# A change to a kernel

A Trainium2 kernel in raw Bass. Each change is traced through the code before it is run; then its result is given, and at the end why.

## The inputs

From the reference program:

~~~python
kernel_name = 'mk_perceiver_d2_seqx_r4_5b85a5'
~~~

The reference program's inputs, by name, type and shape:

~~~text
x: float32 [64, 64, 256]
ctx_1024: float32 [64, 256, 256]
mask_BxS2_ik0: int32 [64, 256]
L0_xattn_Wq: float32 [256, 256]
L0_xattn_bq: float32 [256]
L0_xattn_Wk: float32 [256, 256]
L0_xattn_bk: float32 [256]
L0_xattn_Wv: float32 [256, 256]
L0_xattn_bv: float32 [256]
L0_xattn_Wo: float32 [256, 256]
L0_xattn_bo: float32 [256]
L0_attn_context: float32 [2, 512, 192]
L0_attn_Wq: float32 [256, 1024]
L0_attn_Wk: float32 [192, 1024]
L0_attn_Wv: float32 [192, 1024]
L0_attn_Wout: float32 [1024, 256]
L0_attn_bout: float32 [256]
L0_ffn_ew: float32 [6, 3]
L0_ffn_act_w: float32 [6]
L0_ffn_We: float32 [20, 256, 256]
L0_ffn_be: float32 [20, 256]
L0_ffn_Wq: float32 [6, 256, 256]
L0_ffn_Wk: float32 [6, 256, 256]
L0_ffn_Wv: float32 [6, 256, 256]
L0_ffn_Wo: float32 [6, 256, 256]
L0_ffn_ln_g: float32 [256]
L0_ffn_ln_b: float32 [256]
L1_attn_A: float32 [16]
L1_attn_W_b: float32 [16, 256]
L1_attn_b_b: float32 [16]
L1_attn_W_c: float32 [256, 16]
L1_attn_b_c: float32 [256]
L1_attn_D: float32 [256]
L1_attn_W_t: float32 [1, 256]
L1_attn_b_t: float32 [1]
L1_attn_W_o: float32 [256, 256]
L1_attn_b_o: float32 [256]
L1_ffn_W_fc: float32 [1024, 256]
L1_ffn_b_fc: float32 [1024]
L1_ffn_A_fc: float32 [16, 256]
L1_ffn_B_fc: float32 [1024, 16]
L1_ffn_W_proj: float32 [256, 1024]
L1_ffn_b_proj: float32 [256]
L1_ffn_A_proj: float32 [16, 1024]
L1_ffn_B_proj: float32 [256, 16]
~~~

## The kernel

This version passes the check below. Parts that the changes do not touch are left out, as marked.

~~~python
from contextlib import ExitStack
import concourse.bass as bass
from concourse import mybir
F32 = mybir.dt.float32
I32 = mybir.dt.int32
ALU = mybir.AluOpType
ACT = mybir.ActivationFunctionType
AX = mybir.AxisListType
RMAX = bass.bass_isa.ReduceOp.max
P = 128
B, S, D = 64, 64, 256
TOK = B * S
CTX = 256
DH = D // P
# ... lines 15 to 19 left out
def rows(start, size):
    return bass.ds(start, size)
class Memory:
    def __init__(self, nc, ctx, stage):
        self.nc, self.ctx, self.stage = nc, ctx, stage
        self.sems = []
    def sb(self, name, shape, dt=F32):
        return self.ctx.enter_context(self.nc.sbuf_tensor(f"{self.stage}_{name}", shape, dt))
    def ps(self, name, shape):
        return self.ctx.enter_context(self.nc.psum_tensor(f"{self.stage}_{name}", shape, F32))
    def sem(self, name):
        self.sems.append(self.nc.alloc_semaphore(f"{self.stage}_{name}"))
        return self.sems[-1]
    def block(self):
        self.ctx.callback(self.clear)
        return self.ctx.enter_context(self.nc.Block())
    def clear(self):
        self.nc.clear_and_free_semaphores(self.sems)
        self.nc.all_engine_barrier()
# ... lines 39 to 54 left out
class BlockNorm:
    def __init__(self, mem, const, bank_pair, name="", eps="eps"):
        self.ident, self.mhalf, self.eps = const["ident"], const["mhalf"], const[eps]
# ... lines 58 to 71 left out
    def vector_stats(self, dve, n, x):
        for s in range(SUB):
            ins = dve.bn_stats(self.stats[:, s, :], x[:, s, :])
# ... lines 75 to 77 left out
        for s in range(SUB):
            ins = dve.bn_aggr(self.mean_var[:, s, :], self.stats[:, s, :])
# ... lines 80 to 85 left out
    def vector_apply(self, dve, n, x, has_last, xn=None):
# ... lines 87 to 90 left out
        for s in range(SUB):
            ins = dve.tensor_scalar(xn[:, s, :], x[:, s, :], self.mean_var[:, s, 0:1], self.rstd[:, s:s + 1],
# ... lines 93 to 116 left out
class FfnWeights:
# ... lines 118 to 120 left out
    HI, LO = 0, 1
    NAMES = ("fc", "proj")
    def __init__(self, mem, const, W_fc, b_fc, A_fc, B_fc, W_proj, b_proj, A_proj, B_proj):
        F32R = mybir.dt.float32r
        self.ident = const["ident"]
        self.sources = (W_fc, b_fc, A_fc, B_fc, W_proj, b_proj, A_proj, B_proj)
        F, R = W_fc.shape[0], A_fc.shape[0]
        FT = F // P
# ... lines 129 to 135 left out
        self.wT = {"fc": mem.sb("wT_fc", [P, DH, F]), "proj": mem.sb("wT_proj", [P, FT, D])}
# ... lines 137 to 142 left out
        self.scale = mem.sb("scale", [P, 2])
        self.inv_scale = mem.sb("inv_scale", [P, 2])
        self.w_split = {"fc": mem.sb("ws_fc", [P, 2, DH, F], F32R), "proj": mem.sb("ws_proj", [P, 2, FT, D], F32R)}
        self.w_loaded = {name: mem.sem(f"w_loaded_{name}") for name in self.NAMES}
# ... lines 147 to 168 left out
    def all_turns(self):
        FT, wq, wT = self.FT, self.wq, self.wT
# ... lines 171 to 180 left out
    def lora_products(self, name):
        wT, lora_a, lora_bT, w_split = self.wT, self.lora_a, self.lora_bT, self.w_split
# ... lines 183 to 192 left out
    def load(self, sp):
        W_fc, b_fc, A_fc, B_fc, W_proj, b_proj, A_proj, B_proj = self.sources
        sp.dma_start(self.w["fc"][:, :, :], W_fc.rearrange("(t p) i -> p t i", p=P)).then_inc(self.w_loaded["fc"], 16)
        sp.dma_start(self.w["proj"][:, :, :], W_proj.rearrange("(t p) i -> p t i", p=P)).then_inc(self.w_loaded["proj"], 16)
# ... lines 197 to 205 left out
    def vector_max(self, dve, m):
        name = self.NAMES[m]
        dve.wait_ge(self.w_loaded[name], 16)
# ... lines 209 to 212 left out
    def vector_spread_max(self, dve, bank):
# ... lines 214 to 216 left out
        dve.tensor_scalar(self.max_row[:, :], self.all_max[:, :].to_broadcast([2, P]), 1.0, None, ALU.mult).then_inc(self.max_spread, 1)
# ... lines 218 to 220 left out
    def vector_quantise(self, dve, bank, m):
        one, steps = slice(m, m + 1), m * 4 + 1
        src, q = self.flat(self.w[self.NAMES[m]]), self.flat(self.wq[self.NAMES[m]])
        if m == 0:
            dve.wait_ge(self.max_shared, 1)
            dve.tensor_scalar(self.scale[:, :], bank[:, P:P + 2], 1.0 / self.QMAX, None, ALU.mult).then_inc(self.quant_step, 1)
        dve.wait_ge(self.quant_step, 1)
        dve.reciprocal(self.inv_scale[:, one], self.scale[:, one]).then_inc(self.quant_step, 1)
        dve.wait_ge(self.quant_step, steps + 1)
        dve.tensor_scalar(q, src, self.inv_scale[:, one], self.MAGIC, ALU.mult, ALU.add).then_inc(self.quant_step, 1)
        dve.wait_ge(self.quant_step, steps + 2)
        dve.tensor_scalar(q, q, -self.MAGIC, -self.QMAX - 1.0, ALU.add, ALU.max).then_inc(self.quant_step, 1)
        dve.wait_ge(self.quant_step, steps + 3)
        dve.tensor_scalar(q, q, self.QMAX, self.scale[:, one], ALU.min, ALU.mult).then_inc(self.quant_step, 1)
    def vector_straight_through(self, dve, m):
# ... lines 236 to 239 left out
        dve.tensor_tensor(q, src, q, ALU.add).then_inc(self.quant_done, 1)
# ... lines 241 to 262 left out
    def scalar_copy(self, act, banks, first, end):
        for n in range(first, end):
# ... lines 265 to 267 left out
            act.activation(dst, bank[0:dst.shape[0], 0:dst.shape[1]], ACT.Copy).then_inc(self.prep_copied, 1)
# ... lines 269 to 274 left out
    def vector_merge(self, dve, banks, first, end):
        for n in range(first, end):
# ... lines 277 to 279 left out
            dve.scalar_tensor_tensor(out, bank[:, 0:out.shape[1]], self.LORA, out, ALU.mult, ALU.add).then_inc(self.weights_ready, 1)
    def scalar_hi(self, act, first, end):
        for n in range(first, end):
            out, _, _, split = self.products[n]
            act.wait_ge(self.weights_ready, n + 1)
            act.activation(split[self.HI], out, ACT.Copy).then_inc(self.w_hi, 1)
# ... lines 286 to 290 left out
class WideFront:
    def __init__(self, mem, context, W_q, W_k, W_v, W_out, b_out):
        self.context, self.W_q, self.W_k, self.W_v, self.W_out, self.b_out = context, W_q, W_k, W_v, W_out, b_out
# ... lines 294 to 299 left out
        self.W_LOADS = 4 * 16
# ... lines 301 to 311 left out
        self.w_loaded = [mem.sem(f"w_loaded{i}") for i in range(2)]
        self.w_v_loaded = mem.sem("w_v_loaded")
    def weights(self, sp, pair, par):
        col = rows((pair * 2 + par) * self.DIM, self.DIM)
        for at, w in ((0, self.W_k), (1, self.W_v)):
            sp.dma_start(self.w_kv[:, par, at, :, :], w[:, col].rearrange("(t p) i -> p t i", p=self.CP)).then_inc(self.w_loaded[par], 16)
        sp.dma_start(self.w_qo[:, par, 0:D].rearrange("p (t i) -> p t i", i=self.DIM),
                     self.W_q[:, col].rearrange("(t p) i -> p t i", p=P)).then_inc(self.w_loaded[par], 16)
        sp.dma_start(self.w_qo[:, par, D:2 * D], self.W_out[col, :]).then_inc(self.w_loaded[par], 16)
    def load(self, sp):
        sp.dma_start(self.c_sb, self.context.rearrange("b m c -> (b m) c").rearrange("(t p) c -> p t c", p=P)).then_inc(self.c_loaded, 16)
        self.weights(sp, 0, 0)
# ... lines 324 to 330 stand in the diff
    KT = CTX // P
    UNITS = TOK // P
    STEPS = PAIRS
    PER_BATCH = STEPS // 2
    ROW, ROWS = 4, 2 * DIM
    GROUPS = 2 * DH
    SCALE = DIM ** -0.5
    SHUT = 1e20 * SCALE
    HI, LO = 0, 1
    PASSES = ((HI, HI), (HI, LO), (LO, HI))
    F32R = mybir.dt.float32r
    ident, mhalf = const["ident"], const["mhalf"]
    x_all = front.x_all
    score = [mem.ps(f"score{i}", [P, 512]) for i in range(ROW)]
# ... lines 345 to 359 stand in the diff
    pool_cell = mem.sb("pool_cell", [P, 4])
    mean_var = mem.sb("mean_var", [P, 2])
# ... lines 362 to 366 left out
    ctxT = mem.sb("ctxT", [P, 2, DH, 2 * CTX], F32R)
    qT = mem.sb("qT", [P, 2, DH, 2, S], F32R)
    q_diag = mem.sb("q_diag", [P, 2, 2, DH, 2, 2, S], F32R)
    kT = mem.sb("kT", [P, 2, 2, DH, 2 * CTX], F32R)
    v = mem.sb("v", [P, 2, 2 * KT, D])
    prob = mem.sb("prob", [P, 2, PAIRS, CTX])
    row_min = mem.sb("row_min", [P, 2, PAIRS])
    row_sum = mem.sb("row_sum", [P, 2, PAIRS])
    inv_sum = mem.sb("inv_sum", [P, 2, PAIRS])
    probT = mem.sb("probT", [P, PER_BATCH, 2, KT, P])
# ... lines 377 to 384 stand in the diff
    x_loaded = [mem.sem(f"x_loaded{i}") for i in range(2)]
    ctx_loaded = [mem.sem(f"ctx_loaded{i}") for i in range(2)]
# ... lines 387 to 391 left out
    centred = mem.sem("centred")
    xn_ready = mem.sem("xn_ready")
# ... lines 394 to 399 stand in the diff
    q_spread = mem.sem("q_spread")
    k_hi = mem.sem("k_hi")
    k_ready = mem.sem("k_ready")
    k_copied = mem.sem("k_copied")
    v_ready = mem.sem("v_ready")
    v_copied = mem.sem("v_copied")
# ... lines 406 to 415 left out
    prep_step = mem.sem("prep_step")
    y_mm = mem.sem("y_mm")
# ... lines 418 to 424 stand in the diff
        body(1, 1, False, False)
        with eng.Fori(1, UNITS // 2 - 1) as i:
# ... lines 427 to 430 left out
    def x_of(u):
        return x_all[:, rows(u, 1), :].rearrange("p s d -> p (s d)")
    def later(u):
        return not isinstance(u, int) or u >= 2
    def positive(u):
        return not isinstance(u, int) or u >= 1
    def has_second(u):
        return not isinstance(u, int) or u + 2 < UNITS
    def loads(u, k):
# ... lines 440 to 456 stand in the diff
                .then_inc(mask_loaded[k], 16)
        units(sp, load)
        front.load(sp)
    @block.gpsimd
    def _(pool):
# ... lines 462 to 468 left out
        def inverse_std(u):
            pool.wait_ge(var_ready, u + 1)
            pool.tensor_tensor(var_eps[:, :], mean_var[:, 1:2], const["eps"][:, 0:1], ALU.add).then_inc(eps_added, 1)
            pool.wait_ge(eps_added, u + 1)
# ... lines 473 to 479 stand in the diff
            pool.tensor_tensor(xn[:, :], xn[:, :], rstd[:, :].to_broadcast([P, D]), ALU.mult).then_inc(xn_ready, 1)
        def read_mask(u, k, b):
            if b == 0:
                pool.wait_ge(mask_loaded[k], loads(u, k))
# ... lines 484 to 492 stand in the diff
            pool.wait_ge(q_hi if part == HI else q_copied, u + 1)
            pool.tensor_tensor(q_diag[:, k, part].rearrange("p h b o q -> p (h b) o q"),
                               qT[:, part].bitcast(F32).rearrange("p h b q -> p (h b) q").unsqueeze(2).to_broadcast([P, 2 * DH, 2, S]),
                               parity[:, :].unsqueeze(1).unsqueeze(3).to_broadcast([P, 2 * DH, 2, S]), ALU.mult).then_inc(q_spread, 1)
        def scale_probs(u, t):
# ... lines 498 to 500 left out
            pool.tensor_tensor(prob[:, b, two, :], prob[:, b, two, :], inv_sum[:, b, two].unsqueeze(2).to_broadcast([P, 2, CTX]), ALU.mult)\
                .then_inc(prob_scaled, 1)
        def add_bias(u, k):
            pool.wait_ge(xn_ready, u + 1)
            pool.tensor_tensor(x_of(u), x_of(u), out_bias[:, :], ALU.add).then_inc(bias_added, 1)
        def body(u, k, first, last):
            scale_probs(u, 1)
            if not last:
                read_mask(u + 1, 1 - k, 0)
            scale_probs(u, 2)
# ... lines 511 to 522 stand in the diff
                normalise(u + 2, k)
            scale_probs(u, 7)
            if not last:
# ... lines 526 to 533 left out
        for part in (HI, LO):
            spread(0, 0, part)
        pool.wait_ge(w_loaded, 16 * W_LOADS)
# ... lines 537 to 539 left out
        scale_probs(0, 0)
        units(pool, body)
    @block.tensor
# ... lines 543 to 555 stand in the diff
                pe.wait_ge(v_copied, v_ * 2 - 1)
# ... lines 557 to 581 stand in the diff
                    mm = pe.matmul(ring[oh][:, :], w_kv[:, 0, a, ih, oh * P:(oh + 1) * P], ctxT[:, b, ih, :],
                                   start=(i == 0 and ih == 0), stop=(i == 2 and ih == DH - 1))
            mm.then_inc(k_ready, 1)
        def project_v(v_, b, behind_output):
            pe.wait_ge(k_copied, v_ * 2 + 2)
            if behind_output is not None:
                pe.wait_ge(y_ready, behind_output)
            dst = ring[1 - b]
            for t in range(KT):
                for i, (part_c, part_w) in enumerate(PASSES):
                    for ih in range(DH):
                        mm = pe.matmul(dst[:, t * D:(t + 1) * D], ctxT[:, part_c, ih, (b * KT + t) * P:(b * KT + t + 1) * P],
                                       w_kv[:, 1, part_w, ih, :], start=(i == 0 and ih == 0), stop=(i == 2 and ih == DH - 1))
            mm.then_inc(v_ready, 1)
# ... lines 596 to 614 left out
        def turn_probs(u, t):
            g = u * STEPS + t
            b, s = t // PER_BATCH, t % PER_BATCH
            pe.wait_ge(prob_scaled, g + 1)
            if t > 0 or positive(u):
                pe.wait_ge(turn_copied, g)
            for i in range(2):
                for kt in range(KT):
                    mm = pe.transpose(turn[:, (i * KT + kt) * P:(i * KT + kt + 1) * P], prob[:, b, s * 2 + i, kt * P:(kt + 1) * P], ident[:, :])
            mm.then_inc(turn_ready, 1)
        def attend(u, k, j):
            b, hf = j // DH, j % DH
            pe.wait_ge(turn_copied, u * STEPS + 2 * j + 2)
            if j == 0:
                pe.wait_ge(v_copied, u * 2 + 2)
            if hf == 0 and (b == 1 or positive(u)):
                pe.wait_ge(o_picked, u * 4 + b * 2)
            for kt in range(KT):
                for r in range(ROW):
                    p = hf * ROW + r
                    mm = pe.matmul(heads[r * ROWS:(r + 1) * ROWS, hf * P:(hf + 1) * P], v[:, k, b * KT + kt, p * ROWS:(p + 1) * ROWS],
                                   probT[:, p // 2, p % 2, kt, :], start=(kt == 0), stop=(kt == KT - 1))
            mm.then_inc(heads_ready, 1)
        def body(u, k, first, last):
            nxt = None if last else u + 1
            turn_probs(u, 0)
# ... lines 641 to 666 stand in the diff
            attend(u, k, 2)
            if not last:
                project_v(nxt, 0, None)
            turn_probs(u, 7)
            if not last:
                project_v(nxt, 1, None if first else u)
# ... lines 673 to 680 stand in the diff
            mm = pe.matmul(heads[:, 0:D], oT[:, 0, ih, :], wT[:, O, ih, :], start=(ih == 0), stop=(ih == DH - 1))
        mm.then_inc(y_mm, 1)
        pe.wait_ge(w_lo, 1)
        project_k(0, 0)
        project_k(0, 1)
# ... lines 686 to 689 left out
        units(pe, body)
        attend(UNITS - 1, 1, GROUPS - 1)
        pe.wait_ge(y_ready, UNITS - 1)
# ... lines 693 to 714 stand in the diff
                act.wait_ge(q_spread, v_ * 2)
            for oh in range(DH):
                ins = act.activation(qT[:, HI, oh].rearrange("p b q -> p (b q)"), ring[1][:, oh * P:(oh + 1) * P], ACT.Identity, bias=bias[:, Q, oh:oh + 1])
            ins.then_inc(q_hi, 1)
        def copy_k(v_, k, oh):
            act.wait_ge(k_ready, v_ * 2 + oh + 1)
            act.activation(kT[:, k, HI, oh, :], ring[oh][:, :], ACT.Identity, bias=bias[:, K, oh:oh + 1]).then_inc(k_hi, 1)
        def copy_v(v_, k, b):
            act.wait_ge(v_ready, v_ * 2 + b + 1)
            act.activation(v[:, k, b * KT:(b + 1) * KT, :].rearrange("p t d -> p (t d)"), ring[1 - b][:, :], ACT.Copy).then_inc(v_copied, 1)
        def exp(u, t):
            b, s = t // PER_BATCH, t % PER_BATCH
            act.wait_ge(min_found, u * STEPS + t + 1)
            for i in range(2):
                p = s * 2 + i
                ins = act.activation(prob[:, b, p, :], prob[:, b, p, :], ACT.Exp, bias=row_min[:, b, p:p + 1], scale=-1.0,
                                     accum_out=row_sum[:, b, p:p + 1])
            ins.then_inc(exp_done, 1)
        def copy_turned(u, t):
            act.wait_ge(turn_ready, u * STEPS + t + 1)
            if t >= PER_BATCH or positive(u):
                act.wait_ge(heads_ready, u * GROUPS + t // 2 - 1)
# ... lines 737 to 758 stand in the diff
                exp(u + 1, 1)
                copy_v(u + 1, 1 - k, 0)
            copy_turned(u, 7)
            if not last:
                exp(u + 1, 2)
                copy_v(u + 1, 1 - k, 1)
# ... lines 765 to 773 stand in the diff
        exp(0, 0)
        copy_v(0, 0, 0)
        exp(0, 1)
        copy_v(0, 0, 1)
        copy_x(1)
        exp(0, 2)
        exp(0, 3)
        units(act, body)
    @block.vector
    def _(dve):
        def ln_stats(u, k):
            dve.wait_ge(x_loaded[k], loads(u, k))
            dve.bn_stats(stats[:, :], x_of(u)).then_inc(stats_ready, 1)
# ... lines 787 to 791 left out
        def find_min(u, k, t):
            g = u * STEPS + t
            b, s = t // PER_BATCH, t % PER_BATCH
            if s == 0:
                if b == 0:
                    dve.wait_ge(shut_ready, u + 1)
                if positive(u):
                    dve.wait_ge(turn_ready, (u - 1) * STEPS + (b + 1) * PER_BATCH)
                dve.wait_ge(score_ready, u * 2 + b + 1)
                dve.memset(score_cell[:, :], 0.0)
# ... lines 802 to 808 stand in the diff
            dve.wait_ge(turn_ready, u * STEPS + t + 1)
            if t >= PER_BATCH or positive(u):
                dve.wait_ge(heads_ready, u * GROUPS + t // 2 - 1)
            dve.tensor_copy(probT[:, t % PER_BATCH].rearrange("p i k q -> p (i k q)"), turn[:, :]).then_inc(turn_copied, 1)
        def low(dst, src, hi):
            return dve.tensor_tensor(dst, src, hi.bitcast(F32), ALU.subtract)
        def low_biased(dst, src, b, hi):
            return dve.scalar_tensor_tensor(dst, src, b, hi.bitcast(F32), ALU.add, ALU.subtract)
        def q_lo(v_):
            dve.wait_ge(q_hi, v_ + 1)
            for oh in range(DH):
                lo, hi = (qT[:, part, oh].rearrange("p b q -> p (b q)") for part in (LO, HI))
                ins = low_biased(lo, ring[1][:, oh * P:(oh + 1) * P], bias[:, Q, oh:oh + 1], hi)
            ins.then_inc(q_copied, 1)
# ... lines 823 to 831 stand in the diff
                dve.wait_ge(y_mm, u)
            src = heads[:, 0:DH * P].rearrange("p (w o q) -> p w o q", o=2, q=S)
            dst = oT[:, k, :, b * S:(b + 1) * S]
            dve.tensor_scalar(dst, src[:, :, 0, :], parity[:, 0:1], None, ALU.mult).then_inc(o_picked, 1)
            dve.wait_ge(o_picked, u * 4 + b * 2 + 1)
            dve.scalar_tensor_tensor(dst, src[:, :, 1, :], parity[:, 1:2], dst, ALU.mult, ALU.add).then_inc(o_picked, 1)
# ... lines 838 to 842 left out
        def finish(u, k):
            dve.wait_ge(bias_added, u + 1)
            dve.wait_ge(y_mm, u + 2)
            dve.tensor_tensor(x_of(u), ring[0][:, 0:D], x_of(u), ALU.add).then_inc(y_ready, 1)
        def body(u, k, first, last):
            copy_turned(u, 0)
            invert(u, 2)
            if not first:
# ... lines 851 to 872 stand in the diff
            invert(u, 7)
            pick(u, k, 0)
            if not first:
                finish(u - 1, 1 - k)
            if not last:
                find_min(u + 1, 1 - k, 0)
            copy_turned(u, 6)
            if not last:
                find_min(u + 1, 1 - k, 1)
                invert(u + 1, 0)
                find_min(u + 1, 1 - k, 2)
                find_min(u + 1, 1 - k, 3)
                invert(u + 1, 1)
        dve.wait_ge(pool_set, 3)
        dve.tensor_reduce(parity[:, :], head_mask[:, :].rearrange("p (r o) -> p o r", o=2), AX.X, ALU.add).then_inc(prep_step, 1)
        ln_stats(0, 0)
# ... lines 889 to 896 stand in the diff
        dve.tensor_tensor(out_bias[:, :], heads[:, 0:D], out_bias[:, :], ALU.add).then_inc(prep_step, 1)
        for oh in range(DH):
            k_lo(0, 0, oh)
        dve.wait_ge(w_loaded, 16 * W_LOADS)
        ln_stats(1, 1)
        find_min(0, 0, 0)
        find_min(0, 0, 1)
        invert(0, 0)
        find_min(0, 0, 2)
        find_min(0, 0, 3)
# ... lines 907 to 910 left out
def stage_wide_attention(nc, mem, const, front, x_out):
    CD, KEYS, HEADS, DIM = front.CD, front.KEYS, front.HEADS, front.DIM
# ... lines 913 to 918 left out
    W_LOADS = front.W_LOADS
    KV = 4
    HI, LO = 0, 1
# ... lines 922 to 926 left out
    ident = const["ident"]
    score = mem.ps("score", [P, 2, KEYS])
# ... lines 929 to 936 left out
    c_loaded, bias_loaded, w_loaded, w_v_loaded = front.c_loaded, front.bias_loaded, front.w_loaded, front.w_v_loaded
# ... lines 938 to 980 left out
    q_lo = mem.sem("q_lo")
# ... lines 982 to 1040 left out
    def _(sp):
        def turn_probs(u, u_par, s):
            hf = s // 2
            for part, made in ((HI, part_hi), (LO, part_lo)):
                sp.wait_ge(made, u * SUB + s + 1)
                if u >= 1:
                    sp.wait_ge(turned[part][s], u * 16)
                    sp.wait_ge(pv_ready, u * 2 - 1 + hf)
                sp.dma_start_transpose(out=probT[:, u_par, hf, s % 2, part], in_=parts[:, s % 2, part, :]).then_inc(turned[part][s], 16)
# ... lines 1050 to 1069 left out
    def _(pool):
        def rstd_of(n):
            at = slice(n * SUB, (n + 1) * SUB)
            pool.wait_ge(var_ready, n + 1)
            pool.tensor_scalar(neg_mean[:, at], mean_var[:, at, 0], -1.0, None, ALU.mult).then_inc(var_step, 1)
            pool.tensor_tensor(var_eps[:, at], mean_var[:, at, 1], const["eps"][:, 0:SUB], ALU.add).then_inc(var_step, 1)
            pool.wait_ge(var_step, n * 3 + 2)
            pool.tensor_tensor(rstd[:, at], var_eps[:, at], const["mhalf"][:, 0:SUB], ALU.pow).then_inc(var_step, 1)
            pool.wait_ge(var_step, n * 3 + 3)
            pool.tensor_tensor(shift[:, at], neg_mean[:, at], rstd[:, at], ALU.mult).then_inc(shift_ready, 1)
# ... lines 1080 to 1238 left out
    def _(act):
# ... lines 1240 to 1250 left out
        def normalise(n):
# ... lines 1252 to 1254 left out
            for s in range(SUB):
                at = n * SUB + s
                ins = act.activation(xn_of(n)[:, s, :], x_all[:, at, :], ACT.Identity, bias=shift[:, at:at + 1], scale=rstd[:, at:at + 1])
# ... lines 1258 to 1264 left out
        def exp(u, u_par, s):
            g = u * SUB + s
            act.wait_ge(max_ready, g + 1)
            if not isinstance(g, int) or g >= 2:
                act.wait_ge(part_lo, g - 1)
            act.activation(prob[:, s % 2, :], score[:, s % 2, :], ACT.Exp, bias=neg_max[:, s % 2:s % 2 + 1], scale=SHARP,
                           accum_out=row_sum[:, u_par, s:s + 1]).then_inc(exp_done, 1)
# ... lines 1272 to 1333 left out
    def _(dve):
        def low(dst, src, hi):
            return dve.tensor_tensor(dst, src, hi.bitcast(F32), ALU.subtract)
# ... lines 1337 to 1352 left out
        def add_output(half, hf, n, u_par):
            dve.wait_ge(y_ready, half + 1)
            for s in range(hf * 2, hf * 2 + 2):
                x = x_all[:, rows(n * SUB + s, 1), :].rearrange("p s d -> p (s d)")
                ins = dve.scalar_tensor_tensor(x, misc_ps[:, s % 2 * D:(s % 2 + 1) * D], inv_sum[:, u_par, s:s + 1], x, ALU.mult, ALU.add)
# ... lines 1358 to 1404 left out
        def stats_of(n):
            for s in range(n * SUB, (n + 1) * SUB):
                ins = dve.bn_stats(stats[:, s, :], x_all[:, s, :])
            ins.then_inc(stats_ready, 1)
            dve.wait_ge(stats_ready, n + 1)
            for s in range(n * SUB, (n + 1) * SUB):
                ins = dve.bn_aggr(mean_var[:, s, :], stats[:, s, :])
# ... lines 1412 to 1455 left out
def stage_cell(nc, mem, const, x_in, ew, act_w, W_e, b_e, W_q, W_k, W_v, W_o, ln_g, ln_b, x_out):
    NODES, PREV, HEADS = W_q.shape[0], 5, 8
    DIM = D // HEADS
    EDGES = W_e.shape[0]
    ROW = HEADS // DH
    GROUPS = SUB * DH
    SCALE = DIM ** -0.5
    ITER = NBLK // 2
    ident = const["ident"]
# ... lines 1465 to 1474 left out
    HI, LO = 0, 1
    PASSES = ((HI, HI), (HI, LO), (LO, HI))
    F32R = mybir.dt.float32r
    MAT = DH * D
    EDGE_AT, OUT_AT, FUSED_AT, SET = 0, MAT, 2 * MAT, 5 * MAT
    score = [mem.ps(f"score{i}", [P, 512]) for i in range(ROW)]
    ring = [mem.ps(f"ring{i}", [P, 512]) for i in range(2)]
# ... lines 1482 to 1492 left out
    be = mem.sb("be", [P, DH, EDGES])
# ... lines 1494 to 1513 left out
    w_loaded = mem.sem("w_loaded")
# ... lines 1515 to 1537 left out
    x_loaded = mem.sem("x_loaded")
# ... lines 1539 to 1554 left out
    W_LOADS = 3
# ... lines 1556 to 1574 left out
    EARLY = ROW // 2
# ... lines 1576 to 1651 left out
    def _(pe):
# ... lines 1653 to 1702 left out
        def project_k(c, X, halves=range(DH)):
            k_src = node[:, X, :, place(source[c][1])]
            for oh in halves:
                project_rows(score[oh], 1, oh, k_src).then_inc(proj_ready, 1)
        def project_q(use, n, c, X):
            q_src = node[:, X, :, place(source[c][0])]
            for oh in range(DH):
                project_rows(ring_bank(use + oh, n + oh), 0, oh, q_src).then_inc(ring_ready, 1)
# ... lines 1711 to 1854 left out
    def _(act):
# ... lines 1856 to 1873 left out
        def split_own(number, c):
            act.wait_ge(set_loaded, 32 if isinstance(number, int) and number == 1 else number * 48)
            for at, factor in ((EDGE_AT, ew_sb[:, 3 * c:3 * c + 1]), (OUT_AT, act_sb[:, c:c + 1])):
                ins = act.activation(w_set[:, HI, at:at + MAT], w_stage[:, at:at + MAT], ACT.Copy, scale=factor)
# ... lines 1878 to 1884 left out
        def copy_k(proj, c, halves=range(DH)):
            for oh in halves:
                act.wait_ge(proj_ready, proj + oh + 1)
                act.activation(kT[:, oh, :], score[oh][:, :], ACT.Identity, bias=fused_bias[:, c, 1, oh:oh + 1]).then_inc(proj_copied, 1)
        def copy_q(use, n, c):
            for oh in range(DH):
                act.wait_ge(ring_ready, use + oh + 1)
                act.activation(qT[:, oh, :], ring[(n + oh) % 2][:, :], ACT.Identity, bias=fused_bias[:, c, 0, oh:oh + 1]).then_inc(ring_copied, 1)
        def copy_v(proj, X):
            for pair in range(SUB // 2):
                src = score[2 + pair][:, :].rearrange("p (s d) -> p s d", s=2)
                act.wait_ge(proj_ready, proj + pair + 1)
                for hf in range(DH):
                    for b in range(2):
                        ins = act.activation(v[hf * S:(hf + 1) * S, X, 2 * pair:2 * pair + 2, b, :],
                                             src[b * S:(b + 1) * S, :, hf * P:(hf + 1) * P], ACT.Copy)
                ins.then_inc(proj_copied, 1)
        def exp(a, r, X):
            act.wait_ge(subtracted, a * ROW + r + 1)
            act.activation(prob[:, X, r, :], prob[:, X, r, :], ACT.Exp, scale=SCALE).then_inc(exp_done, 1)
# ... lines 1905 to 1991 left out
    def _(dve):
# ... lines 1993 to 1998 left out
        def low(dst, src, hi, bias=None):
            if bias is None:
                return dve.tensor_tensor(dst, src, hi.bitcast(F32), ALU.subtract)
            return dve.scalar_tensor_tensor(dst, src, bias, hi.bitcast(F32), ALU.add, ALU.subtract)
        dve.wait_ge(w_loaded, 16 * W_LOADS)
        dve.wait_ge(be_copied, 1)
        for c in range(NODES):
# ... lines 2006 to 2013 left out
            for f in range(3):
                n = 3 * c + f
                dve.wait_ge(fused_ready, n + 1)
                ins = dve.tensor_scalar(made[:, f * MAT:(f + 1) * MAT], score[n % 2][:, :], ew_sb[:, n:n + 1], None, ALU.mult)
# ... lines 2018 to 2023 left out
        for n in range(3 * NODES):
            ins = dve.tensor_scalar(fused_bias[:, n // 3, n % 3, :], prep_banks[3][:, n * DH:(n + 1) * DH], ew_sb[:, n:n + 1], None, ALU.mult)
# ... lines 2026 to 2028 left out
        def split_own(number, c):
            dve.wait_ge(set_hi, number * 2 + 1)
            for at, factor in ((EDGE_AT, ew_sb[:, 3 * c:3 * c + 1]), (OUT_AT, act_sb[:, c:c + 1])):
                ins = dve.scalar_tensor_tensor(w_set[:, LO, at:at + MAT], w_stage[:, at:at + MAT], factor, w_set[:, HI, at:at + MAT].bitcast(F32),
# ... lines 2033 to 2124 left out
def stage_context_attention(nc, mem, const, x_in, ctx_in, x_out):
    PAIR = 2 * S
    UNITS = TOK // PAIR
    NBUF = 8
    KT = CTX // P
    ident, mhalf = const["ident"], const["mhalf"]
    x_sb = mem.sb("x", [P, NBUF, D])
    ctx_sb = mem.sb("ctx", [P, NBUF, 2, KT, D])
# ... lines 2133 to 2139 left out
    ctxT = mem.sb("ctxT", [P, 2, DH, 2 * CTX])
# ... lines 2141 to 2148 left out
    score = [mem.ps(f"score{i}", [P, 512]) for i in range(2)]
    probT_ps = mem.ps("probT_ps", [P, 512])
    out_ps = mem.ps("out_ps", [P, 512])
    x_loaded = [mem.sem(f"x_loaded{i}") for i in range(NBUF)]
    ctx_loaded = [mem.sem(f"ctx_loaded{i}") for i in range(NBUF)]
# ... lines 2154 to 2201 left out
    def _(pe):
# ... lines 2203 to 2228 left out
        def turn_probs(u, k):
            j = k % 2
            pe.wait_ge(exp_done, u + 1)
            if exists(u, k, -1):
                pe.wait_ge(probT_copied, u)
            for t in range(KT):
                mm = pe.transpose(probT_ps[:, t * P:(t + 1) * P], prob[:, j, t * P:(t + 1) * P], ident[:, :])
            mm.then_inc(probT_ready, 1)
# ... lines 2237 to 2261 left out
    def _(act):
        def copy_turned(u, k):
            j = k % 2
            for part in range(2):
                bank = turn[(k * 3 + part) % 4]
                act.wait_ge(turned, u * 3 + part + 1)
                if part == 0:
                    if exists(u, k, -2):
                        act.wait_ge(score_ready, u - 1)
                    act.activation(xnT[:, j].rearrange("p h t -> p (h t)"), bank[:, 0:D], ACT.Copy).then_inc(turn_copied, 1)
                else:
                    act.activation(ctxT[:, j, part - 1, :], bank[:, :], ACT.Copy).then_inc(turn_copied, 1)
# ... lines 2274 to 2278 left out
        def exp(u, k):
            j = k % 2
            act.wait_ge(max_ready, u + 1)
            if exists(u, k, -2):
                act.wait_ge(probT_ready, u - 1)
                act.wait_ge(inv_ready, u - 1)
            act.activation(prob[:, j, :], score[j][:, 0:CTX], ACT.Exp, bias=neg_max[:, j:j + 1],
                           accum_out=row_sum[:, j:j + 1]).then_inc(exp_done, 1)
# ... lines 2287 to 2305 left out
    def _(dve):
# ... lines 2307 to 2312 left out
        def copy_turned(u, k):
            dve.wait_ge(turned, u * 3 + 3)
            dve.tensor_copy(ctxT[:, k % 2, 1, :], turn[(k * 3 + 2) % 4][:, :]).then_inc(rest_copied, 1)
# ... lines 2316 to 2355 left out
def stage_scan(nc, mem, const, ffn, x_in, A, W_b, b_b, W_c, b_c, D_skip, W_t, b_t, W_o, b_o):
# ... lines 2357 to 2359 left out
    EARLY = 4
    HI, LO = 0, 1
# ... lines 2362 to 2364 left out
    ident = const["ident"]
# ... lines 2366 to 2392 left out
    w_loaded = mem.sem("w_loaded")
# ... lines 2394 to 2399 left out
    x_loaded = [mem.sem(f"x_loaded{n}") for n in range(EARLY)]
# ... lines 2401 to 2554 left out
    def _(dve):
        def prepare():
# ... lines 2557 to 2565 left out
            for h in range(DH):
                ins = dve.tensor_scalar(woT_skip[:, h, :], woT[:, h, :], skip[:, h:h + 1], None, ALU.mult)
# ... lines 2568 to 2641 left out
def stage_ffn(nc, mem, const, ffn, x_out):
    F, FT = ffn.F, ffn.FT
    HI, LO = 0, 1
# ... lines 2645 to 2665 left out
    def _(pool):
        def add_bias(n):
            pool.wait_ge(norm.xn_ready, n + 1)
            pool.tensor_tensor(of_block(n), of_block(n), ffn.out_bias[:, :].unsqueeze(1).to_broadcast([P, SUB, D]), ALU.add).then_inc(bias_added, 1)
# ... lines 2670 to 2710 left out
    def _(act):
        def turned_hi(n):
            for h in range(DH):
                act.wait_ge(norm.turned, n * DH + h + 1)
                act.activation(xnT[:, HI, h, :], turn_banks[h][:, :], ACT.Copy).then_inc(xn_hi, 1)
        def gelu(n, j, first, last):
            for t in range(FT):
# ... lines 2718 to 2723 left out
                act.activation(hT[:, HI, t, :], fc_banks[t % 4][:, :], ACT.Gelu, bias=fc_bias[:, t:t + 1]).then_inc(gelu_done, 1)
        def store(n, j, first, last):
            act.wait_ge(y_ready, (n + 1) * 2)
            act.dma_start(block_rows(x_out[rows(n * BLK, BLK), :]), of_block(n)).then_inc(y_stored, 16)
# ... lines 2728 to 2736 left out
    def _(dve):
# ... lines 2738 to 2740 left out
        def finish(n):
            dve.wait_ge(bias_added, n + 1)
            for half in range(2):
                x = x_all[:, rows(n * SUB + half * 2, 2), :].rearrange("p s d -> p (s d)")
                dve.wait_ge(out_ready, n * 2 + half + 1)
                dve.tensor_tensor(x, out_banks[half][:, :], x, ALU.add).then_inc(y_ready, 1)
        def low(dst, src, hi):
            return dve.tensor_tensor(dst, src, hi.bitcast(F32), ALU.subtract)
        def turned_lo(n):
            for h in range(DH):
                dve.wait_ge(xn_hi, n * DH + h + 1)
                low(xnT[:, LO, h, :], turn_banks[h][:, :], xnT[:, HI, h, :]).then_inc(norm.turn_copied, 1)
        def split_hidden(n, first):
            for t in range(FT):
# ... lines 2755 to 2757 left out
                low(hT[:, LO, t, :], hidden[:, t, :], hT[:, HI, t, :]).then_inc(hidden_lo, 1)
# ... lines 2759 to 2769 left out
def build(nc, a, out):
# ... lines 2771 to 2773 left out
    def of(prefix, names):
        return [a[prefix + n] for n in names.split()]
    stages = [
        ("cell", stage_cell, of("L0_ffn_", "ew act_w We be Wq Wk Wv Wo ln_g ln_b")),
        ("ctx", stage_context_attention, [a["ctx_1024"]]),
    ]
    with ExitStack() as outer:
        mem = Memory(nc, outer, "const")
        const = {"ident": mem.sb("ident", [P, P])} | {n: mem.sb(n, [P, 8]) for n in ("mhalf", "eps", "eps_cell")}
        with ExitStack() as ctx:
            stage_constants(nc, Memory(nc, ctx, "set"), const)
        with ExitStack() as both:
            shared = Memory(nc, both, "front")
# ... lines 2787 to 2794 stand in the diff
            with ExitStack() as ctx:
                stage(nc, Memory(nc, ctx, name), const, x[n + 1], *args, x[n + 2])
        with ExitStack() as both:
            shared = Memory(nc, both, "tail")
            ffn = FfnWeights(shared, const, *of("L1_ffn_", "W_fc b_fc A_fc B_fc W_proj b_proj A_proj B_proj"))
            both.callback(shared.clear)
            with ExitStack() as ctx:
# ... lines 2802 to 2812 stand in the diff
        args[name] = nc.dram_tensor(f"in_{name}", arrays[f"in_{name}"].shape, mybir.dt.from_np(arrays[f"in_{name}"].dtype),
                                    kind="ExternalInput").ap()
    out = nc.dram_tensor("out", (B, S, D), F32, kind="ExternalOutput").ap()
    build(nc, args, out)
    return run_bass_kernel_spmd(nc, [arrays], core_ids=[0]).results[0]["out"]
~~~

## The check

Each version is built for the chip and then run in the instruction-level simulator with its race detector on. The run must end, and the outputs must be finite and agree with the reference within bounds. A version can fail by a data race, a semaphore race, a deadlock, NaN or inf, wrong values, a read of memory that it has not written, or a refusal by the build. The simulator fills memory that was never written with NaN and refuses most reads of bytes that still belong to an earlier tile.

## Change 1, to the kernel above

~~~diff
--- before.py
+++ after.py
@@ -324,7 +324,7 @@
         sp.dma_start(self.w_v_all, self.W_v.rearrange("(t p) i -> p t i", p=self.CP)).then_inc(self.w_v_loaded, 16)
         sp.dma_start(self.out_bias[:, :], self.b_out.partition_broadcast(P)).then_inc(self.bias_loaded, 16)
         self.weights(sp, 0, 1)
-def stage_masked_attention(nc, mem, const, front, x_in, ctx_in, mask_in, W_q, b_q, W_k, b_k, W_v, b_v, W_o, b_o):
+def stage_masked_attention(nc, mem, const, front, x_in, ctx_in, mask_in, W_turned, b_columns, b_o):
     HEADS, DIM = 16, 16
     HALF_HEADS = P // DIM
     PAIRS = HEADS // 2
@@ -345,15 +345,13 @@
     turn = mem.ps("turn", [P, 512])
     heads = mem.ps("heads", [P, 512])
     ring = [mem.ps(f"ring{i}", [P, 512]) for i in range(2)]
-    w_raw = mem.sb("w_raw", [P, 4, DH, D])
     wT = mem.sb("wT", [P, 4, DH, D])
-    bias_rows = mem.sb("bias_rows", [3 * DH, P])
     bias = mem.sb("bias", [P, 3, DH])
     out_bias = mem.sb("out_bias", [P, D])
     head_mask = mem.sb("head_mask", [P, HALF_HEADS])
-    ctx_sb = mem.sb("ctx", [P, 2, 2, KT, D])
+    ctx_sb = mem.sb("ctx", [P, 2, DH, 2 * CTX])
     mask_sb = mem.sb("mask", [P, 2, 2 * CTX], I32)
-    shut = mem.sb("shut", [P, 2, 2, KT, P])
+    shut = mem.sb("shut", [P, 2, 2, CTX])
     stats = mem.sb("stats", [P, 6])
     cell = mem.sb("cell", [P, 1])
     score_cell = mem.sb("score_cell", [P, 1])
@@ -377,8 +375,7 @@
     parity = mem.sb("parity", [P, 2])
     oT = mem.sb("oT", [P, 2, DH, P])
     w_loaded = mem.sem("w_loaded")
-    w_turned = mem.sem("w_turned")
-    w_copied = mem.sem("w_copied")
+    q_scaled = mem.sem("q_scaled")
     w_hi = mem.sem("w_hi")
     w_lo = mem.sem("w_lo")
     pool_set = mem.sem("pool_set")
@@ -394,6 +391,7 @@
     in_turned = mem.sem("in_turned")
     in_copied = mem.sem("in_copied")
     ctx_hi = mem.sem("ctx_hi")
+    ctx_split = mem.sem("ctx_split")
     q_ready = mem.sem("q_ready")
     q_copied = mem.sem("q_copied")
     q_hi = mem.sem("q_hi")
@@ -418,7 +416,7 @@
     bias_added = mem.sem("bias_added")
     y_ready = mem.sem("y_ready")
     block = mem.block()
-    W_LOADS = 8
+    W_LOADS = 3
     Q, K, V, O = range(4)
     def units(eng, body):
         body(0, 0, True, False)
@@ -440,17 +438,14 @@
         return (u - k) * 8 + 16
     @block.sync
     def _(sp):
-        for n, w in enumerate((W_q, W_k, W_v, W_o)):
-            sp.dma_start(w_raw[:, n], w.rearrange("(t p) i -> p t i", p=P)).then_inc(w_loaded, 16)
-        for n, b in enumerate((b_q, b_k, b_v)):
-            sp.dma_start(bias_rows[n * DH:(n + 1) * DH, :], b.rearrange("(t p) -> t p", p=P)).then_inc(w_loaded, 16)
+        sp.dma_start(wT[:, :, :, :], W_turned).then_inc(w_loaded, 16)
+        sp.dma_start(bias[:, :, :], b_columns).then_inc(w_loaded, 16)
         sp.dma_start(out_bias[:, :], b_o.partition_broadcast(P)).then_inc(w_loaded, 16)
         def load(u, k, first, last):
+            sp.dma_start(x_of(u), x_in[rows(u * P, P), :]).then_inc(x_loaded[k], 16)
             if later(u):
-                sp.wait_ge(in_turned, (u - 1) * 3)
-            sp.dma_start(x_of(u), x_in[rows(u * P, P), :]).then_inc(x_loaded[k], 16)
-            sp.dma_start(ctx_sb[:, k].rearrange("p b t d -> p b (t d)"),
-                         ctx_in[rows(u * 2, 2)].rearrange("b (p t) d -> p b (t d)", t=KT)).then_inc(ctx_loaded[k], 16)
+                sp.wait_ge(ctx_split, u - 1)
+            sp.dma_start(ctx_sb[:, k], ctx_in[rows(u, 1)].rearrange("u p h c -> p (u h) c")).then_inc(ctx_loaded[k], 16)
             if later(u):
                 sp.wait_ge(shut_ready, u - 1)
             sp.dma_start(mask_sb[:, k, :], mask_in[rows(u * 2, 2)].rearrange("b c -> (b c)").partition_broadcast(P))\
@@ -473,7 +468,7 @@
             pool.tensor_tensor(rstd[:, :], var_eps[:, :], mhalf[:, 0:1], ALU.pow).then_inc(rstd_ready, 1)
         def normalise(u, k):
             if positive(u):
-                pool.wait_ge(in_turned, u * 3 - 2)
+                pool.wait_ge(in_turned, u)
             pool.wait_ge(rstd_ready, u + 1)
             pool.tensor_tensor(xn[:, :], x_of(u), mean_var[:, 0:1].to_broadcast([P, D]), ALU.subtract).then_inc(centred, 1)
             pool.wait_ge(centred, u + 1)
@@ -484,9 +479,7 @@
                 if later(u):
                     pool.wait_ge(min_found, (u - 1) * STEPS)
                 pool.tensor_tensor(pool_cell[:, 2 + k:3 + k], mhalf[:, 0:1], mhalf[:, 0:1], ALU.add)
-            ins = pool.tensor_scalar(shut[:, k, b].rearrange("p t r -> p r t"),
-                                     mask_sb[:, k, b * CTX:(b + 1) * CTX].rearrange("p (r t) -> p r t", t=KT), 0.0, SHUT,
-                                     ALU.is_equal, ALU.mult)
+            ins = pool.tensor_scalar(shut[:, k, b, :], mask_sb[:, k, b * CTX:(b + 1) * CTX], 0.0, SHUT, ALU.is_equal, ALU.mult)
             if b == 1:
                 ins.then_inc(shut_ready, 1)
         def spread(u, k, part):
@@ -511,12 +504,11 @@
             scale_probs(u, 3)
             if not last:
                 read_mask(u + 1, 1 - k, 1)
+                spread(u + 1, 1 - k, HI)
             scale_probs(u, 4)
             if not last:
-                spread(u + 1, 1 - k, HI)
+                spread(u + 1, 1 - k, LO)
             scale_probs(u, 5)
-            if not last:
-                spread(u + 1, 1 - k, LO)
             scale_probs(u, 6)
             if not last and has_second(u):
                 inverse_std(u + 2)
@@ -543,13 +535,6 @@
     def _(pe):
         keep_clock(pe, ident, score[0], 24)
         pe.wait_ge(w_loaded, 16 * W_LOADS)
-        for n in range(4):
-            for ih in range(DH):
-                for t in range(DH):
-                    mm = pe.transpose(score[n][:, ih * D + t * P:ih * D + (t + 1) * P], w_raw[:, n, t, ih * P:(ih + 1) * P], ident[:, :])
-            mm.then_inc(w_turned, 1)
-        pe.transpose(heads[:, 0:3 * DH], bias_rows[:, :], ident[0:3 * DH, 0:3 * DH]).then_inc(w_turned, 1)
-        pe.wait_ge(w_copied, 6)
         def turn_x(v_, k):
             pe.wait_ge(xn_ready, v_ + 1)
             if positive(v_):
@@ -557,25 +542,19 @@
             for h in range(DH):
                 mm = pe.transpose(ring[1][:, h * P:(h + 1) * P], xn[:, h * P:(h + 1) * P], ident[:, :])
             mm.then_inc(in_turned, 1)
-        def turn_ctx(v_, k, h):
-            if h == 0:
-                pe.wait_ge(ctx_loaded[k], loads(v_, k))
-                if positive(v_):
-                    pe.wait_ge(v_copied, v_ * 2)
-            else:
-                pe.wait_ge(in_copied, v_ * 3 + 1)
-            for t in range(2 * KT):
-                mm = pe.transpose(ring[h][:, t * P:(t + 1) * P], ctx_sb[:, k, t // KT, t % KT, h * P:(h + 1) * P], ident[:, :])
-            mm.then_inc(in_turned, 1)
         def project_q(v_):
-            pe.wait_ge(in_copied, v_ * 3 + 3)
+            pe.wait_ge(in_copied, v_ + 1)
             for oh in range(DH):
                 for ih in range(DH):
                     mm = pe.matmul(ring[1][:, oh * P:(oh + 1) * P], wT[:, Q, ih, oh * P:(oh + 1) * P], xnT[:, ih, :],
                                    start=(ih == 0), stop=(ih == DH - 1))
             mm.then_inc(q_ready, 1)
         def project_k(v_, oh):
-            if oh == 1:
+            if oh == 0:
+                pe.wait_ge(ctx_split, v_ + 1)
+                if positive(v_):
+                    pe.wait_ge(v_copied, v_ * 2)
+            else:
                 pe.wait_ge(q_copied, v_ + 1)
             for i, (a, b) in enumerate(PASSES):
                 for ih in range(DH):
@@ -641,26 +620,23 @@
             if not first:
                 attend(u - 1, 1 - k, GROUPS - 1)
             if not last:
-                turn_ctx(nxt, 1 - k, 0)
+                project_q(nxt)
             turn_probs(u, 1)
             scores(u, k, 1)
-            if not last:
-                turn_ctx(nxt, 1 - k, 1)
             turn_probs(u, 2)
             attend(u, k, 0)
+            if not last:
+                project_k(nxt, 0)
             turn_probs(u, 3)
             if not last:
-                project_q(nxt)
-                project_k(nxt, 0)
+                project_k(nxt, 1)
             turn_probs(u, 4)
             attend(u, k, 1)
-            if not last:
-                project_k(nxt, 1)
-            turn_probs(u, 5)
             if not first:
                 if not last:
                     pe.wait_ge(k_copied, nxt * 2 + 1)
                 project_o(u - 1, 1 - k)
+            turn_probs(u, 5)
             if not last:
                 scores(nxt, 1 - k, 0)
             turn_probs(u, 6)
@@ -673,8 +649,7 @@
                 if has_second(u):
                     turn_x(u + 2, k)
         turn_x(0, 0)
-        turn_ctx(0, 0, 0)
-        turn_ctx(0, 0, 1)
+        pe.wait_ge(q_scaled, 2)
         project_q(0)
         pe.wait_ge(prep_step, 2)
         for ih in range(DH):
@@ -693,22 +668,19 @@
         project_o(UNITS - 1, 1)
     @block.scalar
     def _(act):
-        act.wait_ge(w_turned, 1)
-        act.activation(wT[:, Q].rearrange("p h o -> p (h o)"), score[Q][:, :], ACT.Copy, scale=-SCALE).then_inc(w_copied, 1)
-        for n in range(1, 4):
-            act.wait_ge(w_turned, n + 1)
-            act.activation(wT[:, n].rearrange("p h o -> p (h o)"), score[n][:, :], ACT.Copy).then_inc(w_copied, 1)
-        act.wait_ge(w_turned, 5)
-        act.activation(bias[:, Q, :], heads[:, 0:DH], ACT.Copy, scale=-SCALE).then_inc(w_copied, 1)
-        act.activation(bias[:, K:V + 1, :].rearrange("p n h -> p (n h)"), heads[:, DH:3 * DH], ACT.Copy).then_inc(w_copied, 1)
-        act.wait_ge(w_copied, 6)
+        act.wait_ge(w_loaded, 16 * W_LOADS)
         act.activation(w_kv[:, :, HI].rearrange("p n h o -> p n (h o)"), wT[:, K:V + 1].rearrange("p n h o -> p n (h o)"), ACT.Copy).then_inc(w_hi, 1)
+        act.activation(wT[:, Q].rearrange("p h o -> p (h o)"), wT[:, Q].rearrange("p h o -> p (h o)"), ACT.Copy, scale=-SCALE).then_inc(q_scaled, 1)
+        act.activation(bias[:, Q, :], bias[:, Q, :], ACT.Copy, scale=-SCALE).then_inc(q_scaled, 1)
+        act.wait_ge(q_scaled, 2)
         def copy_x(v_):
-            act.wait_ge(in_turned, v_ * 3 + 1)
+            act.wait_ge(in_turned, v_ + 1)
             act.activation(xnT[:, :, :].rearrange("p h t -> p (h t)"), ring[1][:, 0:D], ACT.Copy).then_inc(in_copied, 1)
-        def copy_ctx(v_, h):
-            act.wait_ge(in_turned, v_ * 3 + 2 + h)
-            act.activation(ctxT[:, HI, h, :], ring[h][:, :], ACT.Copy).then_inc(ctx_hi, 1)
+        def split_ctx(v_, k):
+            act.wait_ge(ctx_loaded[k], loads(v_, k))
+            if positive(v_):
+                act.wait_ge(v_ready, v_ * 2)
+            act.activation(ctxT[:, HI].rearrange("p h c -> p (h c)"), ctx_sb[:, k].rearrange("p h c -> p (h c)"), ACT.Copy).then_inc(ctx_hi, 1)
         def copy_q(v_):
             act.wait_ge(q_ready, v_ + 1)
             if positive(v_):
@@ -737,22 +709,19 @@
             act.activation(probT[:, t % PER_BATCH].rearrange("p i k q -> p (i k q)"), turn[:, :], ACT.Copy).then_inc(turn_copied, 1)
         def body(u, k, first, last):
             if not last:
-                copy_ctx(u + 1, 0)
+                split_ctx(u + 1, 1 - k)
+                copy_q(u + 1)
             copy_turned(u, 1)
-            if not last:
-                copy_ctx(u + 1, 1)
             copy_turned(u, 2)
             exp(u, 4)
+            exp(u, 5)
             copy_turned(u, 3)
-            exp(u, 5)
             if not last:
-                copy_q(u + 1)
+                copy_k(u + 1, 1 - k, 0)
             exp(u, 6)
             if not last:
-                copy_k(u + 1, 1 - k, 0)
+                copy_k(u + 1, 1 - k, 1)
             exp(u, 7)
-            if not last:
-                copy_k(u + 1, 1 - k, 1)
             copy_turned(u, 5)
             if not last:
                 exp(u + 1, 0)
@@ -765,9 +734,8 @@
                 if has_second(u):
                     copy_x(u + 2)
                 exp(u + 1, 3)
+        split_ctx(0, 0)
         copy_x(0)
-        copy_ctx(0, 0)
-        copy_ctx(0, 1)
         copy_q(0)
         copy_k(0, 0, 0)
         copy_k(0, 0, 1)
@@ -802,7 +770,7 @@
             for i in range(2):
                 p = s * 2 + i
                 ins = dve.tensor_tensor_reduce(prob[:, b, p, :], score[p % ROW][:, p // ROW * CTX:(p // ROW + 1) * CTX],
-                                               shut[:, k, b].rearrange("p t r -> p (t r)"), 1.0, 3.4e38, ALU.add, ALU.min,
+                                               shut[:, k, b, :], 1.0, 3.4e38, ALU.add, ALU.min,
                                                row_min[:, b, p:p + 1])
             ins.then_inc(min_found, 1)
         def copy_turned(u, t):
@@ -823,9 +791,10 @@
         def k_lo(v_, k, oh):
             dve.wait_ge(k_hi, v_ * DH + oh + 1)
             low_biased(kT[:, k, LO, oh, :], ring[oh][:, :], bias[:, K, oh:oh + 1], kT[:, k, HI, oh, :]).then_inc(k_copied, 1)
-        def ctx_lo(v_, h):
-            dve.wait_ge(ctx_hi, v_ * DH + h + 1)
-            low(ctxT[:, LO, h, :], ring[h][:, :], ctxT[:, HI, h, :]).then_inc(in_copied, 1)
+        def ctx_lo(v_, k):
+            dve.wait_ge(ctx_hi, v_ + 1)
+            low(ctxT[:, LO].rearrange("p h c -> p (h c)"), ctx_sb[:, k].rearrange("p h c -> p (h c)"),
+                ctxT[:, HI].rearrange("p h c -> p (h c)")).then_inc(ctx_split, 1)
         def pick(u, k, b):
             dve.wait_ge(heads_ready, u * GROUPS + (b + 1) * DH)
             if b == 0 and later(u):
@@ -851,22 +820,20 @@
                 pick(u - 1, 1 - k, 1)
             invert(u, 3)
             if not last:
-                ctx_lo(u + 1, 0)
+                ctx_lo(u + 1, 1 - k)
             find_min(u, k, 4)
             if not last:
-                ctx_lo(u + 1, 1)
+                q_lo(u + 1)
+            find_min(u, k, 5)
             if not last and has_second(u):
                 ln_stats(u + 2, k)
-            find_min(u, k, 5)
+            find_min(u, k, 6)
             invert(u, 4)
-            find_min(u, k, 6)
-            if not last:
-                q_lo(u + 1)
+            find_min(u, k, 7)
             invert(u, 5)
-            find_min(u, k, 7)
-            copy_turned(u, 4)
             if not last:
                 k_lo(u + 1, 1 - k, 0)
+            copy_turned(u, 4)
             invert(u, 6)
             if not last:
                 k_lo(u + 1, 1 - k, 1)
@@ -889,8 +856,8 @@
         dve.wait_ge(w_hi, 1)
         merge = "p n h o -> p n (h o)"
         low(w_kv[:, :, LO].rearrange(merge), wT[:, K:V + 1].rearrange(merge), w_kv[:, :, HI].rearrange(merge)).then_inc(w_lo, 1)
-        for h in range(DH):
-            ctx_lo(0, h)
+        ctx_lo(0, 0)
+        dve.wait_ge(w_loaded, 16 * W_LOADS)
         dve.tensor_copy(oT[:, 0], bias[:, V, :].unsqueeze(2).to_broadcast([P, DH, P])).then_inc(prep_step, 1)
         q_lo(0)
         dve.wait_ge(y_mm, 1)
@@ -2787,8 +2754,8 @@
             front = WideFront(shared, *of("L0_attn_", "context Wq Wk Wv Wout bout"))
             both.callback(shared.clear)
             with ExitStack() as ctx:
-                stage_masked_attention(nc, Memory(nc, ctx, "mask"), const, front, x[0], a["ctx_1024"], a["mask_BxS2_ik0"],
-                                       *of("L0_xattn_", "Wq bq Wk bk Wv bv Wo bo"))
+                stage_masked_attention(nc, Memory(nc, ctx, "mask"), const, front, x[0], a["ctx_turned"], a["mask_BxS2_ik0"],
+                                       *of("L0_xattn_", "W_turned b_columns bo"))
             with ExitStack() as ctx:
                 stage_wide_attention(nc, Memory(nc, ctx, "wide"), const, front, x[1])
         for n, (name, stage, args) in enumerate(stages):
@@ -2802,11 +2769,20 @@
                 stage_scan(nc, Memory(nc, ctx, "scan"), const, ffn, x[3], *of("L1_attn_", "A W_b b_b W_c b_c D W_t b_t W_o b_o"))
             with ExitStack() as ctx:
                 stage_ffn(nc, Memory(nc, ctx, "ffn"), const, ffn, x[4])
+def laid_out(np, inputs):
+    a = {name: np.asarray(value) for name, value in inputs.items()}
+    def halves(w):
+        return w.reshape(DH, P, -1).transpose(1, 0, 2)
+    a["ctx_turned"] = a["ctx_1024"].reshape(B // 2, 2, CTX, DH, P).transpose(0, 4, 3, 1, 2).reshape(B // 2, P, DH, 2 * CTX)
+    a["L0_xattn_W_turned"] = np.stack([halves(a.pop("L0_xattn_" + w).T) for w in ("Wq", "Wk", "Wv", "Wo")], axis=1)
+    a["L0_xattn_b_columns"] = np.stack([a.pop("L0_xattn_" + b).reshape(DH, P).T for b in ("bq", "bk", "bv")], axis=1)
+    return a
 def kernel(**inputs):
     import concourse.bacc as bacc
     import numpy as np
     from concourse.bass_utils import run_bass_kernel_spmd
     nc = bacc.Bacc("TRN2", target_bir_lowering=False, num_devices=1)
+    inputs = laid_out(np, inputs)
     arrays, args = {}, {}
     for name, value in inputs.items():
         arrays[f"in_{name}"] = np.ascontiguousarray(value)
~~~

### Trace

1. Hunks in diff order.
- Signature: W_turned and b_columns replace the raw weights.
- Buffers: w_raw and bias_rows go. ctx_sb becomes [P,2,DH,512] and shut becomes [P,2,2,CTX].
- Semaphores: q_scaled and ctx_split arrive; w_turned and w_copied go. W_LOADS goes from 8 to 3.
- Sync: three weight loads. In `load`, the x DMA moves above the wait, and the ctx DMA waits on ctx_split.
- Pool: `normalise` counts in_turned by one per unit, the mask is not permuted, and `spread` moves earlier.
- PE: weight and context transposes go; project_q, project_k and project_o are reordered.
- ACT: Q is scaled in place, split_ctx replaces copy_ctx, and the body is reordered.
- DVE: ctx_lo works on the whole unit, and q_lo, find_min and k_lo are reordered.
- Host: `laid_out` makes the new arrays.

2. Shapes. `halves(w.T)` gives [128,2,256]; four stacked on axis 1 give [128,4,2,256], the shape of wT. Each bias reshaped (2,128).T is [128,2]; three stacked give [128,3,2]. ctx_turned is [32,128,2,512], so `"u p h c -> p (u h) c"` on one unit gives [128,2,512], equal to ctx_sb[:, k]. The key order is plain c for both ctxT and shut, so the mask matches. V is tiled in the same plain order as the scores. Shapes agree.

3. Space. ctx_sb was 2·2·2·256·4 = 8192 bytes and is 2·2·512·4 = 8192. shut is unchanged, and w_raw returns 8192. Nothing grows.

4. Prologue weights. ACT waits `w_loaded` at 48, which is the full total of three DMAs. It reads wT K and V for w_kv HI, then scales wT Q and bias Q in place, each incrementing q_scaled. PE does `pe.wait_ge(q_scaled, 2)` before project_q(0), and ACT waits for 2 itself before copy_q reads bias Q. DVE's q_lo follows q_hi, which follows that wait. DVE's read of bias V has its own new wait on w_loaded. All covered.

5. ctx_sb reuse. split_ctx(v) waits ctx_loaded and writes ctxT HI; ctx_lo waits `ctx_hi >= v+1`, reads ctx_sb and ctxT HI, and increments ctx_split. The sync load for u waits `ctx_split >= u - 1`, so unit u-2 has been fully read. For u=2 that is ctx_split 1, the lo of unit 0. The ctx DMA of unit 2 also follows the wait that consumed unit 0's ctx_loaded count. Closed by `sp.wait_ge(ctx_split, u - 1)`.

6. ctxT overwrite. split_ctx(v) waits `v_ready >= v*2`, so both project_v of v-1 are complete, and project_k came before them on PE. MATMULs complete in program order by the Trainium skill's TensorE page. The LO half follows through ctx_hi.

7. x load. Does moving the x DMA matter? First the memory: `x_of(u)` is x_all[:, rows(u,1), :], one slot per unit, so x(2) overwrites nothing of x(0). No data race from the bytes.

8. Now its semaphore. The line is `sp.dma_start(x_of(u), x_in[rows(u * P, P), :]).then_inc(x_loaded[k], 16)`, with k alternating, so units 0 and 2 share x_loaded[0]. The consumer is `dve.wait_ge(x_loaded[k], loads(u, k))`, with loads(0,0)=16 and loads(2,0)=32. Sync order by hand:
- three weight DMAs;
- load(0): x0, ctx0, mask0, with no waits since later(0) is false;
- load(1): x1, ctx1, mask1, no waits;
- load(2): x2 is issued at once, and only then comes `wait_ge(ctx_split, 1)`.

So x0 and x2 are both in flight toward x_loaded[0], with nothing between them that consumed x0's count.

9. Can x2 help ln_stats(0) pass its 16? The skill's DMA page says a DMA's 16 is the sum of one increment per engine finishing independently, and that two DMAs in flight sharing one semaphore can meet the first's threshold early. For x0 and x2, eight engines of each make 16 while half of x0 is missing. Before the change, `sp.wait_ge(in_turned, (u - 1) * 3)` stood above the x DMA: at u=2 it needed 3, hence turn_x(0), which depends on ln_stats(0) having seen x0. That ordering is gone. The same-queue issue order of x0 before x2 does not settle it, since completion is not FIFO per issuing engine.

10. Middle trip, u=4. x4 follows load(3)'s waits: ctx_split >= 2 and shut_ready >= 2. ctx_split 2 is ctx_lo(1), in DVE body(0). ln_stats(2) sits later in the same body, after find_min(0,4), q_lo(1) and find_min(0,5). shut_ready 2 comes from Pool's read_mask in body(0), which also does not require ln_stats(2). So x4's increments are not ordered after the wait for 32 either. The same holds on the other parity and on each later trip.

11. Mask load: it still waits `shut_ready >= u-1` before reusing mask_loaded[k], and read_mask consumed it. Fine.

12. Deadlock in the reordered body, u in the middle. PE project_q(u+1) needs in_copied u+2, from copy_x(u+1), which ACT runs at the end of body(u-1). ACT copy_q(u+1) before copy_turned(u,1) needs that project_q, which PE issues before turn_probs(u,1). project_k(u+1,0) needs ctx_lo(u+1), behind invert(u,3), whose exp ran in body(u-1). project_k(u+1,1) needs q_lo(u+1), behind find_min(u,4), fed by scores(u,k,1) earlier on PE. k_lo(u+1,0) before copy_turned(u,4) needs copy_k after copy_turned(u,3), and PE has passed turn_probs(u,3) by then. project_o's wait for k_copied (u+1)*2+1 is met by that k_lo. No cycle in the printed lines.

13. Ring banks. ring[0]: project_k oh 0 waits v_copied v*2, project_o waits the first k_lo, and project_v waits y_ready. ring[1]: project_q follows copy_x, project_k oh 1 waits q_copied, and project_v waits k_copied v*2+2. Ordered.

14. Weighing. The rest of the rewrite holds up; the moved x DMA breaks the count on x_loaded[0] on the first units, on every schedule as a matter of ordering, since no wait separates x0's and x2's increments. Even if x0 happens to land first, the wait for 16 can be met by different increments. The forecast is a semaphore race at ln_stats(0), with x_loaded[0].

Verdict before the run: it fails with a semaphore race (chance of passing: 6 in 100).

### Result

The version failed with a semaphore race.

~~~text
SemaphoreRace: DVE (I-2208) waits for semaphore $110 mask_x_loaded0 >= 16, which can be met by SP (I-92) (incremented it to 16) and also by SP (I-117) (incremented it to 32): on hardware the wait may pass after either.
~~~

## Trying a fix

Steps 8 and 9 found this fault. SP I-92 is x0, raising `mask_x_loaded0` to 16; I-117 is x2, raising it to 32; DVE I-2208 is `ln_stats(0, 0)`. A repair must put x2 behind that wait; the existing `ctx_split` wait can do so.

~~~diff
--- before.py
+++ after.py
@@ -443,7 +443,7 @@
         sp.dma_start(out_bias[:, :], b_o.partition_broadcast(P)).then_inc(w_loaded, 16)
         def load(u, k, first, last):
-            sp.dma_start(x_of(u), x_in[rows(u * P, P), :]).then_inc(x_loaded[k], 16)
             if later(u):
                 sp.wait_ge(ctx_split, u - 1)
+            sp.dma_start(x_of(u), x_in[rows(u * P, P), :]).then_inc(x_loaded[k], 16)
             sp.dma_start(ctx_sb[:, k], ctx_in[rows(u, 1)].rearrange("u p h c -> p (u h) c")).then_inc(ctx_loaded[k], 16)
             if later(u):
~~~

`ctx_split >= u - 1` means `ctx_lo(u - 2)` is done, and DVE passes the wait of `ln_stats(u - 2)` earlier: in the prologue for units 0 and 1, otherwise one body before. The same holds for both parities. No cycle appears, since `ctx_lo(u - 2)` needs nothing of x(u). What remains is a second fault hidden by the first, in the reordered bodies or the left-out lines. Chance of passing: 88 in 100.

The patched version passed the check.

The run confirms that the race is gone and that nothing behind it shows in the simulator; the patched version was not run on a chip. The patch cures the fault with the wait that the context load needs anyway. The try said that a repair must put x2 behind the wait of `ln_stats(0)`; that is too strict, since x2 would also be safe if it were ordered after x0's full count on `x_loaded[0]`, the increments which that wait counts. It gives up issuing x before unit u-2's context is split, which is more order than x needs. A wait above the x load on `stats_ready`, raised by `ln_stats` itself, would likely also serve; no run tested it.

## Why change 1 failed

The deciding rule is in the message, and the Trainium skill's DMA page agrees: a DMA's 16 is a sum over engines, so two transfers in flight on one semaphore can meet a threshold before the first has landed. Before the change, `sp.wait_ge(in_turned, (u - 1) * 3)` kept unit u's x behind `turn_x` of unit u-2, and so behind that unit's `ln_stats`. A chip could read x stale (not run).

The trace in hindsight. The forecast was right. Steps 8 and 9 decided it: the parity sharing of `x_loaded[0]`, the order of the sync queue, and the removed `in_turned` wait. Step 10's later trip recounts correctly.

Step 7 rests on the left-out allocation of `x_all`, though `x_of(u)` shows one slot per unit. The deadlock, ring-bank and context-buffer doubts of steps 5, 6, 12 and 13 are settled for the simulator by the patched version, which keeps those lines apart from the place of the x DMA; no chip run is shown.

To carry over. When a DMA that increments a semaphore shared with an earlier DMA is moved above a wait, check that it is still ordered after the consumer's wait for the earlier count, or after the increments which that wait counts, even if its destination bytes are fresh.
